# A change to a kernel

A Trainium2 kernel in Tile for eight cores. Each change is traced through the code before it is run; then its result is given, and at the end why.

## The inputs

From the reference program:

~~~python
kernel_name = 'mk_seq_postln_d1_jaxref_r8_fe7d10'
~~~

The reference program's inputs, by name, type and shape, before any split over the cores:

~~~text
L0_attn_x: bfloat16 [2, 1024, 128]
L0_attn_W_in: bfloat16 [128, 512]
L0_attn_conv_w: bfloat16 [256, 1, 4]
L0_attn_conv_b: bfloat16 [256]
L0_attn_W_x: bfloat16 [256, 32]
L0_attn_W_dt: bfloat16 [256, 256]
L0_attn_b_dt: bfloat16 [256]
L0_attn_A_log: bfloat16 [16]
L0_attn_D: bfloat16 [256]
L0_attn_W_out: bfloat16 [256, 128]
L0_ffn_w_g: bfloat16 [128, 8]
L0_ffn_c_fc: bfloat16 [8, 128, 512]
L0_ffn_c_proj: bfloat16 [8, 512, 128]
~~~

## The kernel

This version passes the check below.

~~~python
import contextlib
import concourse.bass as bass
import concourse.tile as tile
from concourse import mybir
A = mybir.AluOpType
F = mybir.ActivationFunctionType
ET = mybir.EngineType
AX = mybir.AxisListType
bf = mybir.dt.bfloat16
f32 = mybir.dt.float32
u32 = mybir.dt.uint32
G8 = [list(range(8))]
NQ = 2
T = 1024 // NQ
H = T // 2
CAP = 640.0
LN_EPS = 1e-5
POOL_B = {0: (1, 4, 5), 1: (1, 3, 5)}
CARRY = (2, 3, 4)
def input_shard_spec():
    return {
        "L0_attn_x": ("core_a", None, None),
        "L0_attn_W_dt": (None, ("core_b", "hbm")),
        "L0_attn_b_dt": (("core_b", "hbm"),),
    }
def kernel(tc, ins, outs):
    nc = tc.nc
    v, s, pl, pe, sp = nc.vector, nc.scalar, nc.gpsimd, nc.tensor, nc.sync
    x, W_in, conv_w, conv_b = (ins["L0_attn_" + k] for k in ("x", "W_in", "conv_w", "conv_b"))
    W_x, W_dt, b_dt, A_log = (ins["L0_attn_" + k] for k in ("W_x", "W_dt", "b_dt", "A_log"))
    Dp, W_out = ins["L0_attn_D"], ins["L0_attn_W_out"]
    w_g, c_fc, c_proj = ins["L0_ffn_w_g"], ins["L0_ffn_c_fc"], ins["L0_ffn_c_proj"]
    out = outs[0]
    with (
        tc.sbuf_pool(name="c", bufs=1) as c,
        tc.sbuf_pool(name="w", bufs=2) as w,
        tc.psum_pool(name="ps", bufs=1) as ps_,
    ):
        def P(tag, shape, dt_=f32, name=None):
            return ps_.tile(shape, dt_, tag=tag, name=name or tag, bufs={"r": 3, "m": 1, "y": 1, "e": 2, "f": 1}[tag])
        wu = c.tile([128, 256], bf, name="wu")
        v.memset(wu[:], 0.0)
        xt = [c.tile([128, 4, 128], bf, name=f"xt{q}") for q in range(NQ)]
        cwb = c.tile([128, 2, 128, 4], bf, name="cwb")
        Wi = c.tile([128, 256], bf, name="Wi")
        sp.dma_start(out=xt[0][:], in_=x[0, 0:T, :].rearrange("(p j) d -> p j d", j=4))
        cwf = conv_w[:].rearrange("c o k -> o (c k)")
        for m in range(2):
            s.dma_start(out=cwb[:, m].rearrange("p c k -> p (c k)"), in_=cwf[:, 512 * m:512 * m + 512].to_broadcast([128, 512]))
        sp.dma_start(out=Wi[:], in_=W_in[:, 0:256])
        sp.dma_start(out=xt[1][:], in_=x[0, T:2 * T, :].rearrange("(p j) d -> p j d", j=4))
        s.preload_act_table_set("silu_and_others")
        cb = c.tile([128, 2], bf, name="cb")
        s.dma_start(out=cb[:], in_=conv_b[:].rearrange("(m p) -> p m", p=128))
        Wd = c.tile([128, 2, 64], bf, name="Wd")
        sp.dma_start(out=Wd[:], in_=W_dt[:].rearrange("(m p) n -> p m n", p=128))
        Wx = c.tile([128, 2, 32], bf, name="Wx")
        sp.dma_start(out=Wx[:], in_=W_x[:].rearrange("(m p) n -> p m n", p=128))
        bd = c.tile([128, 1], bf, name="bd")
        for h in range(2):
            sp.dma_start(out=bd[64 * h:64 * h + 64, :], in_=b_dt[:].unsqueeze(1))
        Al = c.tile([16, 1], bf, name="Al")
        sp.dma_start(out=Al[:], in_=A_log[:].unsqueeze(1))
        Dt = c.tile([128, 2], bf, name="Dt")
        sp.dma_start(out=Dt[:], in_=Dp[:].rearrange("(m p) -> p m", p=128))
        Wf = c.tile([128, 8, 512], bf, name="Wf")
        sp.dma_start(out=Wf[:], in_=c_fc[:].rearrange("e p h -> p e h"))
        Wo = c.tile([128, 4, 128], bf, name="Wo")
        wg = c.tile([128, 8], bf, name="wg")
        Wp = c.tile([128, 8, 4, 128], bf, name="Wp")
        xow = [c.tile([128, 128], bf, name=f"xow{q}") for q in range(NQ)]
        def late_loads():
            sp.dma_start(out=Wp[:], in_=c_proj[:].rearrange("e (p k) d -> p e k d", k=4))
            for h in range(2):
                sp.dma_start(out=Wo[64 * h:64 * h + 64], in_=W_out[:].rearrange("(g p) d -> p g d", p=64))
        pid_v = v.partition_id()
        pid_p = pl.partition_id()
        g_v = v.snap(pid_v % 4)
        b4_v = v.snap((pid_v // 4) * 4)
        g_p = pl.snap(pid_p % 4)
        ones = c.tile([128, 512], bf, name="ones")
        pl.memset(ones[:], 1.0)
        E = c.tile([128, 384], bf, name="E")
        pl.affine_select(E[:], ones[:, 0:384], [[-1, 384]], A.is_equal, 0.0, base=128, channel_multiplier=1)
        ident = E[:, 128:256]
        rep = c.tile([128, 2, 8, 8, 16], bf, name="rep")
        R16 = c.tile([16, 8, 16], bf, name="R16")
        bs = c.tile([128, 8, 64], bf, name="bs")
        bs0 = c.tile([128, 8, 64], bf, name="bs0")
        T3 = c.tile([128, 4, 128], bf, name="T3")
        M8 = c.tile([128, 8, 128], bf, name="M8")
        FB = c.tile([128, 128], bf, name="FB")
        io8 = c.tile([128, 8], u32, name="io8")
        nhalf = c.tile([128, 1], f32, name="nhalf")
        hf = c.tile([128, 1], f32, name="hf")
        ygz = [c.tile([128, 8, 64], bf, name=f"yg{q}") for q in range(NQ)]
        Wk = c.tile([128, 4, 256], bf, name="Wk")
        WBC = c.tile([128, 2, 2, 8, 16], bf, name="WBC")
        sel = c.tile([128, 2, 64], bf, name="sel")
        selD = c.tile([128, 2, 64], bf, name="selD")
        wz = c.tile([128, 64], bf, name="wz")
        Ap = c.tile([128, 1], f32, name="Ap")
        bdf = c.tile([128, 1], f32, name="bdf")
        nbd = c.tile([128, 1], f32, name="nbd")
        c30 = c.tile([128, 1], f32, name="c30")
        eps = c.tile([128, 1], f32, name="eps")
        Apos = c.tile([128, 1], f32, name="Apos")
        xT = c.tile([128, 3 + 1024], bf, name="xT")
        xc = [c.tile([128, 2, T], bf, name=f"xc{q}") for q in range(NQ)]
        zs = c.tile([128, NQ, H], bf, name="zs")
        cbd = c.tile([128, 2, 128], bf, name="cbd")
        Br = [c.tile([128, T], bf, name=f"Br{q}") for q in range(NQ)]
        Cr = [c.tile([128, T], bf, name=f"Cr{q}") for q in range(NQ)]
        dt = [c.tile([128, H], bf, name=f"dt{q}") for q in range(NQ)]
        du = [c.tile([128, H], bf, name=f"du{q}") for q in range(NQ)]
        us = [c.tile([128, 8, 2, H], bf, name=f"us{q}") for q in range(NQ)]
        def warm(n, tag="e", N=256):
            d = P(tag, [128, 512], name="warm")
            for _ in range(n):
                pe.matmul(d[:, 0:N], wu[:, 0:128], wu[:, 0:N], start=True, stop=True)
        def conv_weights(m):
            v.tensor_tensor(Wk[:, :, 128 * m:128 * m + 128].rearrange("p k c -> p c k"), cwb[:, m],
                            Wi[:, 128 * m:128 * m + 128].unsqueeze(2).to_broadcast([128, 128, 4]), A.mult)
        def transpose_x(q):
            tp = P("fy"[q], [128, T], bf, name="tp")
            for j in range(4):
                pe.transpose(tp[:, 128 * j:128 * j + 128], xt[q][:, j, :], ident)
            dst = xT[:, 3 + q * T:3 + (q + 1) * T].rearrange("d (p j) -> d j p", j=4)
            src = tp[:].rearrange("d (j p) -> d j p", j=4)
            if q == 0:
                s.activation(dst, src, F.Copy)
            else:
                v.tensor_copy(dst, src)
        def conv(q):
            for m in range(2):
                ps = P("r", [128, T], name="xcp")
                for k in range(4):
                    pe.matmul(ps[:], Wk[:, k, 128 * m:128 * m + 128], xT[:, q * T + k:q * T + k + T], start=k == 0, stop=False)
                pe.matmul(ps[:], cbd[:, m, :], ones[:], start=False, stop=True)
                s.activation(xc[q][:, m, :], ps[:], F.Silu)
        def conv0():
            for m in range(2):
                for c0, c1 in ((0, H), (H, T)):
                    ps = P("r", [128, T], name="xcp")
                    for k in range(4):
                        pe.matmul(ps[:, c0:c1], Wk[:, k, 128 * m:128 * m + 128], xT[:, k + c0:k + c1], start=k == 0, stop=k == 3)
                    s.activation(xc[0][:, m, c0:c1], ps[:, c0:c1], F.Silu, bias=cb[:, m:m + 1])
        def zgate():
            ps = P("f", [128, NQ, H], name="zp")
            for q in range(NQ):
                for h in range(2):
                    pe.matmul(ps[64 * h:64 * h + 64, q, :], wz[:], xT[:, 3 + q * T + h * H:3 + q * T + (h + 1) * H], start=True, stop=True)
            s.activation(zs[:].rearrange("p q t -> p (q t)"), ps[:].rearrange("p q t -> p (q t)"), F.Silu)
        dtp, up, ex, eL = {}, {}, {}, {}
        def delta_mm(q):
            dtp[q] = P("e", [128, H], name="dtp")
            up[q] = P("e", [128, H], name="up")
            for m in range(2):
                for h in range(2):
                    pe.matmul(dtp[q][64 * h:64 * h + 64, :], Wd[:, m, :], xc[q][:, m, h * H:(h + 1) * H], start=m == 0, stop=m == 1)
            xm = w.tile([128, H], f32, tag="xm", name="xm")
            ex[q] = w.tile([128, H], f32, tag="ex", name="ex")
            if q == 0:
                v.tensor_scalar(xm[:], dtp[q][:], bdf[:], 30.0, A.add, A.min)
                s.activation(ex[q][:], xm[:], F.Exp)
            else:
                s.activation(xm[:], dtp[q][:], F.Relu, bias=nbd[:], scale=-1.0)
                s.activation(ex[q][:], xm[:], F.Exp, bias=c30[:], scale=-1.0)
        def up_mm(q):
            for m in range(2):
                for h in range(2):
                    pe.matmul(up[q][64 * h:64 * h + 64, :], sel[:, m, :], xc[q][:, m, h * H:(h + 1) * H], start=m == 0, stop=m == 1)
        def delta_ln(q):
            eL[q] = w.tile([128, H], f32, tag="L", name="L")
            s.activation(eL[q][:], ex[q][:], F.Ln, bias=1.0)
        def delta_dt(q):
            v.scalar_tensor_tensor(dt[q][:], dtp[q][:], bdf[:], eL[q][:], A.add, A.max)
        def delta_du(q):
            v.tensor_tensor(du[q][:], up[q][:], dt[q][:], A.mult)
        def u_dma(q, js):
            for j in js:
                for h in range(2):
                    k = 64 * h + 8 * j
                    sp.dma_start(out=us[q][:, j, h, :], in_=du[q][k:k + 8, :].unsqueeze(1).to_broadcast([8, 16, H]))
        def bc(q, a):
            dst = (Br, Cr)[a][q]
            ps = P("fm"[a], [128, T], name="bcp")
            for m in range(2):
                pe.matmul(ps[:], WBC[:, m, a].rearrange("p c n -> p (c n)"), xc[q][:, m, :], start=m == 0, stop=m == 1)
            s.activation(dst[:], ps[:], F.Copy)
        at, bt, ht, hct = {}, {}, {}, {}
        yps = {}
        def rep_mm(src, j):
            ps = P("r", [128, T], name="rp")
            for h in range(2):
                pe.matmul(ps[:, h * H:(h + 1) * H], rep[:, h, j].rearrange("k c n -> k (c n)"), src[:], start=True, stop=True)
            return ps
        def rep_a(q, j):
            act_a(q, j, rep_mm(dt[q], j))
        def act_a(q, j, ps):
            at[q, j] = w.tile([128, T], f32, tag="a", name="a", bufs=12)
            s.activation(at[q, j][:], ps[:], F.Exp, scale=Ap[:])
        def rep_u(q, j):
            ps = rep_mm(du[q], j)
            s.activation(us[q][:, j].rearrange("p h t -> p (h t)"), ps[:], F.Copy)
        def emit_b(q, j, src=None):
            t = w.tile([128, T], bf, tag="b", name="b", bufs=8)
            if src is None:
                src = us[q][:, j].rearrange("p h t -> p (h t)")
            (pl if j in POOL_B[q] else v).tensor_tensor(t[:], src, Br[q][:], A.mult)
            bt[q, j] = t
        def emit_scan(q, j):
            t = w.tile([128, T], bf, tag="h", name="hh", bufs=10)
            init = 0.0 if q == 0 or j in CARRY else ht[q - 1, j][:, T - 1:T]
            v.tensor_tensor_scan(t[:], at[q, j][:], bt[q, j][:], init, A.mult, A.add)
            ht[q, j] = t
        def carry(j):
            s.activation(bt[1, j][:, 0:1], ht[0, j][:, T - 1:T], F.Identity, scale=at[1, j][:, 0:1], bias=bt[1, j][:, 0:1])
        def emit_hc(q, j, eng=None):
            t = w.tile([128, T], bf, tag="hc", name="hc", bufs=8)
            (eng or pl).tensor_tensor(t[:], ht[q, j][:], Cr[q][:], A.mult)
            hct[q, j] = t
        def emit_y(q, j):
            if j == 0:
                yps[q] = P("y", [128, H], name="y")
                for m in range(2):
                    for h in range(2):
                        pe.matmul(yps[q][64 * h:64 * h + 64, :], selD[:, m, :], xc[q][:, m, h * H:(h + 1) * H], start=m == 0, stop=False)
            for h in range(2):
                pe.matmul(yps[q][64 * h:64 * h + 64, :], bs[:, j, :], hct[q, j][:, h * H:(h + 1) * H], start=False, stop=j == 7)
        ya = [c.tile([128, 8, 64], bf, name=f"ya{q}") for q in range(NQ)]
        ca = [c.tile([128, 8, 16], bf, name=f"ca{q}") for q in range(NQ)]
        oa = [c.tile([128, 8, 128], bf, name=f"oa{q}") for q in range(NQ)]
        X = {}
        def gate_y(q):
            v.tensor_tensor(ygz[q][:, bass.ds(b4_v, 4), :], yps[q][:].rearrange("p (t s) -> p s t", s=4),
                            zs[:, q, :].rearrange("p (t s) -> p s t", s=4), A.mult)
        def exchange_y(q):
            n = X["cc"].remote_dma_broadcast_einops(ya[q][:], ygz[q][:], remote_sem=X["cc"].sems[q], rearrange="R p S f -> S p R f")
            X["cc"].wait_inc(X["cc"].sems[q], n, acquire=[ya[q][:]])
        def ln_stats(src):
            st = w.tile([128, 6], f32, tag="st", name="st")
            v.bn_stats(st[:], src)
            mv = w.tile([128, 2], f32, tag="mv", name="mv")
            v.bn_aggr(mv[:], st[:])
            rs = w.tile([128, 1], f32, tag="rs", name="rs")
            ve = w.tile([128, 1], f32, tag="ve", name="ve")
            v.tensor_scalar(ve[:], mv[:, 1:2], LN_EPS, None, A.add)
            pl.tensor_tensor(rs[:], ve[:], nhalf[:], A.pow)
            return mv, rs
        def ln_stats_act(q, src):
            st = w.tile([128, 6], f32, tag="st", name="st")
            v.bn_stats(st[:], src)
            if q == 0:
                emit_b(1, 6)
            mv = w.tile([128, 2], f32, tag="mv", name="mv")
            v.bn_aggr(mv[:], st[:])
            rs = w.tile([128, 1], f32, tag="rs", name="rs")
            if q == 0:
                lv = w.tile([128, 1], f32, tag="lv", name="lv")
                s.activation(lv[:], mv[:, 1:2], F.Ln, bias=eps[:])
                s.activation(nmean[:], mv[:, 0:1], F.Copy, scale=-1.0)
                s.activation(rs[:], lv[:], F.Exp, scale=-0.5)
            else:
                s.activation(rs[:], mv[:, 1:2], F.Abs_reciprocal_sqrt, bias=eps[:])
            return mv, rs
        xb = [c.tile([128, 128], bf, name=f"xb{q}") for q in range(NQ)]
        oh = [c.tile([128, 2, 8], bf, name=f"oh{q}") for q in range(NQ)]
        ohp = c.tile([128, NQ, 2, 8], f32, name="ohp")
        pw = [c.tile([128, 2], f32, name=f"pw{q}") for q in range(NQ)]
        xT1 = [c.tile([128, 128], bf, name=f"xT1_{q}") for q in range(NQ)]
        tk, nms, cen = {}, {}, {}
        nmean = c.tile([128, 1], f32, name="nmean")
        def tokens_r(q):
            tk[q] = P("m", [128, 128], name="po")
            pe.matmul(tk[q][:], ident, xow[q][:], start=True, stop=False)
        def tokens_a(q):
            po = tk[q]
            for r in range(8):
                for h in range(2):
                    hs = slice(64 * h, 64 * h + 64)
                    pe.matmul(po[hs, :], ya[q][hs, r, :], Wo[hs, r % 4, :], start=False, stop=r == 7)
            if q == 0:
                rp7 = rep_mm(dt[1], 7)
                emit_scan(1, 2)
            tk[q] = (po,) + ln_stats_act(q, po[:])
            if q == 1:
                cen[q] = w.tile([128, 128], bf, tag="cen", name="cen")
                v.tensor_scalar(cen[q][:], po[:], tk[q][1][:, 0:1], None, A.subtract)
            if q == 0:
                nms["rp7"] = rp7
        def tokens_b(q):
            sx, mv, rs = tk[q]
            if q == NQ - 1:
                dg = w.tile([128, 128], bf, tag="dg", name="dg")
                v.tensor_scalar(dg[:], ident, rs[:], None, A.mult)
                tp = P("y", [128, 128], name="tp1")
                pe.matmul(tp[:], cen[q][:], dg[:], start=True, stop=True)
                pl.tensor_scalar(xb[q][:], cen[q][:], rs[:], None, A.mult)
                tk[q] = tp
                return
            else:
                nm = w.tile([128, 1], f32, tag="nm", name="nm")
                s.activation(nm[:], nmean[:], F.Copy, scale=rs[:])
                s.activation(xb[q][:], sx[:], F.Identity, bias=nm[:], scale=rs[:])
                act_a(1, 7, nms["rp7"])
            tp = P("f", [128, 128], bf, name="tp1")
            pe.transpose(tp[:], xb[q][:], ident)
            tk[q] = tp
        def tokens_c(q):
            if q == NQ - 1:
                v.tensor_copy(xT1[q][:], tk[q][:])
            else:
                s.activation(xT1[q][:], tk[q][:], F.Copy)
        gt = {}
        def gate_l(q):
            lp = gt[q] = P("m", [128, 8], name="lp")
            pe.matmul(lp[:], xT1[q][:], wg[:], start=True, stop=True)
        def gate_max(q):
            tv = gt[q, "v"] = w.tile([128, 8], f32, tag="tv", name="tv")
            v.max(tv[:], gt[q][:])
        def gate_ix(q):
            tv = gt[q, "v"]
            ti = gt[q, "i"] = w.tile([128, 8], u32, tag="ti", name="ti")
            v.max_index(ti[:], tv[:], gt[q][:])
            d = w.tile([128, 1], f32, tag="d", name="d")
            v.tensor_tensor(d[:], tv[:, 0:1], tv[:, 1:2], A.subtract)
            tk[q] = d
        def gate_oh(q):
            v.tensor_tensor(oh[q][:], io8[:].unsqueeze(1).to_broadcast([128, 2, 8]),
                            gt[q, "i"][:, 0:2].unsqueeze(2).to_broadcast([128, 2, 8]), A.is_equal)
        def gate_t(q):
            t = w.tile([128, 1], f32, tag="t", name="t")
            s.activation(t[:], tk[q][:], F.Tanh, scale=0.5)
            tk[q] = t
        def gate_b(q):
            if q == 0:
                for k in range(2):
                    s.activation(pw[q][:, k:k + 1], tk[q][:], F.Identity, bias=hf[:], scale=0.5 - k)
                for k in range(2):
                    s.activation(ohp[:, q, k, :], oh[q][:, k, :], F.Copy, scale=pw[q][:, k:k + 1])
                return
            for k in range(2):
                v.tensor_scalar(pw[q][:, k:k + 1], tk[q][:], 0.5 - k, 0.5, A.mult, A.add)
            v.tensor_tensor(ohp[:, q], oh[q][:], pw[q][:].unsqueeze(2).to_broadcast([128, 2, 8]), A.mult)
        def ffn(q, tags, sizes, after):
            ggs = {}
            eo = {}
            def fc(e):
                split = q == 1 and e in (0, 7)
                pss = []
                for k in range(4):
                    if k == 0 or (k == 2 and (q, e) == (1, 0)):
                        pss.append(P("m" if (q, e) == (1, 2) else "r", [128, 4, 128], name="fp"))
                    pe.matmul(pss[-1][:, k, :], Wf[:, e].rearrange("d (p k) -> d k p", k=4)[:, k, :], xT1[q][:], start=True, stop=True)
                if split:
                    ggs[e] = []
                    for i in range(2):
                        gh = w.tile([128, 2, 128], bf, tag="gh", name="gh", bufs=4)
                        s.activation(gh[:], pss[i % len(pss)][:, 2 * i:2 * i + 2, :], F.Gelu)
                        ggs[e] += [gh[:, 0, :], gh[:, 1, :]]
                else:
                    gg = w.tile([128, 4, 128], bf, tag="gg", name="gg", bufs=5)
                    s.activation(gg[:], pss[0][:], F.Gelu)
                    ggs[e] = [gg[:, k, :] for k in range(4)]
            first = [sum(sizes[:i]) for i in range(len(sizes))]
            def proj(e):
                i = max(i for i in range(len(sizes)) if first[i] <= e)
                if e == first[i]:
                    eo[i] = P(tags[i], [128, sizes[i], 128], name="eo")
                for k in range(4):
                    pe.matmul(eo[i][:, e - first[i], :], ggs[e][k], Wp[:, e, k, :], start=k == 0, stop=k == 3)
            after(-1, eo)
            ahead = 3 + q
            for e in range(ahead):
                fc(e)
                if e == 1 - q:
                    after(-0.7, eo)
            after(-0.5, eo)
            for e in range(8):
                if e + ahead < 8:
                    fc(e + ahead)
                after(e - 0.25, eo)
                proj(e)
                after(e, eo)
            return eo
        def exchange_oh(q):
            n = X["cc"].remote_dma_broadcast_einops(ca[q][:], oh[q][:].rearrange("p k e -> p (k e)"),
                                                    remote_sem=X["cc"].sems[2 + q], repeat="R p f -> S p R f")
            X["cc"].wait_inc(X["cc"].sems[2 + q], n, acquire=[ca[q][:]])
        cnt = {}
        csum = c.tile([128, 2, 16], bf, name="csum")
        def count(q2):
            if q2 == 0:
                cnt["b"] = P("f", [128, NQ, 2, 8], name="base")
            base = cnt["b"]
            first = q2 == 0
            def add(o, m, src, stop=False):
                nonlocal first
                pe.matmul(o, m, src, start=first, stop=stop)
                first = False
            def flat(q):
                return base[:, q].rearrange("p k e -> p (k e)")
            all_ = ones[:, 0:128]
            for r in range(8):
                add(flat(q2), M8[:, r, :], ca[q2][:, r, :])
            if q2 == 1:
                add(flat(0), FB[:], csum[:, 0, :])
                for g in range(2):
                    add(base[:, :, 1, :], all_, csum[:, g, 0:8].unsqueeze(1).to_broadcast([128, NQ, 8]), stop=g == 1)
            else:
                for r in range(8):
                    add(flat(1), all_ if r < 4 else FB[:], ca[q2][:, r, :])
                for r in range(8):
                    add(base[:, :, 1, :], all_, ca[q2][:, r, 0:8].unsqueeze(1).to_broadcast([128, NQ, 8]))
            return base
        def weights():
            base = count(1)
            kw = w.tile([128, 2, 8], f32, tag="kw", name="kw")
            v.scalar_tensor_tensor(kw[:], base[:, 1], CAP, ohp[:, 1], A.is_lt, A.mult)
            k0 = w.tile([128, 2, 8], f32, tag="k0", name="k0")
            v.scalar_tensor_tensor(k0[:], base[:, 0], CAP, oh[0][:], A.is_lt, A.mult)
            wq = w.tile([128, 8], f32, tag="wq", name="wq")
            v.tensor_tensor(wq[:], kw[:, 0, :], kw[:, 1, :], A.add)
            keep = w.tile([128, 2], f32, tag="keep", name="keep")
            v.tensor_reduce(keep[:], k0[:], AX.X, A.add)
            return wq, keep
        S0 = {}
        so0 = c.tile([128, 128], f32, name="so0")
        def choices0(k, e0):
            if e0 == 0:
                S0["mk", k] = c.tile([128, 8, 128], bf, name=f"mk{k}")
            v.tensor_tensor(S0["mk", k][:, e0:e0 + 2, :], S0["eo"][e0 // 2][:],
                            ohp[:, 0, k, e0:e0 + 2].unsqueeze(2).to_broadcast([128, 2, 128]), A.mult)
        def choices_mm(k, e0, n):
            if (k, e0) == (0, 0):
                S0["s"] = P("e", [128, 2, 128], name="S0")
            S0[k] = S0["s"][:, k, :]
            for e in range(e0, e0 + n):
                pe.matmul(S0[k], ident, S0["mk", k][:, e, :], start=k + e == 0, stop=k == 1 and e == 7)
        def finish(q, so_, mv, rs):
            ob = c.tile([128, 128], bf, name=f"ob{q}")
            v.tensor_scalar(ob[:], so_[:], mv[:, 0:1], rs[:], A.subtract, A.mult)
            dst = out[:, q * T:(q + 1) * T, :].rearrange("b (p g) d -> p b (g d)", g=4)
            parts = [slice(0, 64), slice(64, 128)] if q else [slice(0, 128)]
            got = []
            for i, p in enumerate(parts):
                sem = X["cc"].sems[4 + q + i]
                got.append((sem, X["cc"].remote_dma_broadcast_einops(oa[q][p], ob[p], remote_sem=sem, repeat="R p f -> S p R f")))
            for i, p in enumerate(parts):
                X["cc"].wait_inc(*got[i], acquire=[oa[q][p]])
                (pl if q and not i else sp).dma_start(out=dst[p], in_=oa[q][p].rearrange("p (b g) d -> p b (g d)", b=2))
        with tc.manual_schedule(engines={ET.Activation, ET.PE, ET.DVE, ET.Pool, ET.SP}):
            v.memset(xT[:, 0:3], 0.0)
            v.memset(c30[:], 30.0)
            v.memset(eps[:], LN_EPS)
            warm(9)
            transpose_x(0)
            warm(3)
            for m in range(2):
                conv_weights(m)
            v.tensor_copy(R16[:], ident[0:16, 0:16].unsqueeze(1).to_broadcast([16, 8, 16]))
            for m in range(2):
                v.tensor_copy(sel[:, m, :], E[:, bass.ds(g_v * 64 + (128 - 128 * m), 64)])
            for m in range(2):
                v.tensor_copy(WBC[:, m], Wx[:, m, :].rearrange("p (a n) -> p a n", a=2).unsqueeze(2).to_broadcast([128, 2, 8, 16]))
            for m in range(2):
                v.tensor_scalar(cbd[:, m, :], ident, cb[:, m:m + 1], None, A.mult)
            v.tensor_copy(bdf[:], bd[:])
            v.tensor_scalar(nbd[:], bd[:], -1.0, 30.0, A.mult, A.add)
            conv0()
            transpose_x(1)
            for h in range(2):
                r = slice(64 * h, 64 * h + 64)
                pl.tensor_copy(rep[r, h].rearrange("k j c n -> k (j c) n"),
                               ident[r, 64 * h:64 * h + 64].unsqueeze(2).to_broadcast([64, 64, 16]))
                pl.memset(rep[r, 1 - h], 0.0)
            pl.affine_select(bs0[:], ones[:].rearrange("p (j k) -> p j k", j=8), [[128, 8], [-16, 64]], A.is_ge, 0.0,
                             base=0, channel_multiplier=1)
            pl.affine_select(bs[:], bs0[:], [[-128, 8], [16, 64]], A.is_ge, 0.0, base=15, channel_multiplier=-1)
            pl.iota(io8[:], [[1, 8]], base=0, channel_multiplier=0)
            pl.memset(T3[:, 0, :], 0.0)
            for k, op in ((1, A.is_gt), (2, A.is_ge)):
                pl.affine_select(T3[:, k, :], ones[:, 0:128], [[1, 128]], op, 0.0, base=0, channel_multiplier=-1)
            pl.memset(T3[:, 3, :], 1.0)
            pl.memset(nhalf[:], -0.5)
            pl.memset(hf[:], 0.5)
            for q in range(NQ):
                pl.memset(ygz[q][:], 0.0)
            for q in range(NQ):
                pl.tensor_copy(xow[q][:], xt[q][:, bass.ds(g_p, 1), :].rearrange("p o d -> p (o d)"))
            def masks():
                for r in range(8):
                    k = pl.snap((pid_p + (7 - r)) // 8 + pid_p // 4)
                    pl.tensor_copy(M8[:, r, :], T3[:, bass.ds(k + (r < 4), 1), :].rearrange("p o t -> p (o t)"))
                pl.tensor_copy(FB[:], T3[:, bass.ds((pid_p // 4) * 3, 1), :].rearrange("p o t -> p (o t)"))
            s.preload_act_table_set("natural_log_exp_and_others")
            delta_mm(0)
            Aps = P("m", [128, 512], name="Aps")
            pe.matmul(Aps[:, 0:1], R16[:].rearrange("k c n -> k (c n)"), Al[:], start=True, stop=True)
            s.activation(Apos[:], Aps[:, 0:1], F.Exp)
            delta_ln(0)
            bc(0, 0)
            up_mm(0)
            warm(9, "y")
            for m in range(2):
                v.tensor_scalar(selD[:, m, :], sel[:, m, :], Dt[:, m:m + 1], None, A.mult)
            delta_dt(0)
            v.tensor_scalar(Ap[:], Apos[:], -1.0, None, A.mult)
            delta_du(0)
            u_dma(0, range(2, 8))
            late_loads()
            rep_a(0, 0)
            b00 = w.tile([128, T], bf, tag="b", name="b", bufs=8)
            for h, tag in ((0, "r"), (1, "y")):
                ps = P(tag, [128, H], name="rp")
                pe.matmul(ps[:], rep[:, h, 0].rearrange("k c n -> k (c n)"), du[0][:], start=True, stop=True)
                v.tensor_tensor(b00[:, h * H:(h + 1) * H], ps[:], Br[0][:, h * H:(h + 1) * H], A.mult)
            bt[0, 0] = b00
            rep_u(0, 1)
            rep_a(0, 1)
            bc(0, 1)
            xs = contextlib.ExitStack()
            X["cc"] = xs.enter_context(tc.collective(replica_groups=G8, sems=7, shared_outs=[t[:] for t in ya + ca + oa]))
            pl.dma_start(out=wz[:], in_=W_in[:, bass.ds(g_p * 64 + 256, 64)])
            masks()
            emit_b(0, 1)
            pl.dma_start(out=wg[:], in_=w_g[:, :])
            emit_scan(0, 0)
            emit_hc(0, 0)
            for j in range(2, 7):
                rep_a(0, j)
            s.preload_act_table_set("silu_and_others")
            conv(1)
            zgate()
            s.preload_act_table_set("natural_log_exp_and_others")
            emit_scan(0, 1)
            emit_b(0, 2)
            emit_b(0, 3)
            emit_hc(0, 1)
            emit_b(0, 4)
            emit_b(0, 5)
            emit_scan(0, 2)
            emit_hc(0, 2)
            emit_y(0, 0)
            emit_scan(0, 3)
            emit_hc(0, 3)
            emit_y(0, 1)
            emit_scan(0, 4)
            emit_b(0, 6)
            delta_mm(1)
            delta_ln(1)
            rep_a(0, 7)
            up_mm(1)
            warm(6, "m")
            emit_hc(0, 4)
            bc(1, 0)
            emit_y(0, 2)
            emit_scan(0, 5)
            emit_hc(0, 5)
            emit_y(0, 3)
            warm(5, "m")
            emit_scan(0, 6)
            emit_hc(0, 6)
            emit_b(0, 7)
            delta_dt(1)
            delta_du(1)
            u_dma(1, range(3, 8))
            rep_a(1, 0)
            rep_u(1, 0)
            rep_u(1, 1)
            rep_a(1, 1)
            emit_scan(0, 7)
            emit_hc(0, 7)
            emit_b(1, 0)
            emit_b(1, 1)
            emit_scan(1, 0)
            rep_u(1, 2)
            bc(1, 1)
            emit_y(0, 4)
            emit_y(0, 5)
            emit_y(0, 6)
            emit_y(0, 7)
            rep_a(1, 2)
            emit_b(1, 3)
            emit_b(1, 2)
            rep_a(1, 3)
            carry(2)
            rep_a(1, 4)
            rep_a(1, 5)
            carry(3)
            gate_y(0)
            exchange_y(0)
            emit_hc(1, 0)
            emit_scan(1, 1)
            emit_b(1, 4)
            emit_b(1, 5)
            rep_a(1, 6)
            carry(4)
            tokens_r(0)
            tokens_a(0)
            warm(8, "e")
            emit_y(1, 0)
            emit_hc(1, 1)
            tokens_b(0)
            warm(4, "e")
            tokens_c(0)
            s.preload_act_table_set("gelu_and_others")
            emit_scan(1, 3)
            emit_b(1, 7)
            emit_hc(1, 2)
            emit_hc(1, 3)
            def after0(e, eo):
                if e == -1:
                    gate_l(0)
                    emit_scan(1, 4)
                    emit_scan(1, 5)
                    gate_max(0)
                    emit_hc(1, 4)
                    emit_scan(1, 6)
                    gate_ix(0)
                    gate_oh(0)
                    emit_hc(1, 5)
                    exchange_oh(0)
                    emit_hc(1, 6)
                    emit_scan(1, 7)
                    emit_hc(1, 7, v)
                if e == -0.5:
                    emit_y(1, 1)
                    emit_y(1, 2)
                    warm(2, "f")
                if e == 0:
                    gate_t(0)
                    gate_b(0)
                if e == 0:
                    emit_y(1, 3)
                if e == 2:
                    emit_y(1, 4)
                    emit_y(1, 5)
                if e == 2.75:
                    emit_y(1, 6)
                    emit_y(1, 7)
                    S0["eo"] = eo
                    choices0(0, 0)
                    gate_y(1)
                    exchange_y(1)
            ffn(0, "eerr", (2, 2, 2, 2), after0)
            s.preload_act_table_set("abs_reciprocal_sqrt_and_small")
            choices0(1, 0)
            choices0(0, 2)
            choices0(1, 2)
            choices0(0, 4)
            choices0(1, 4)
            choices0(0, 6)
            tokens_r(1)
            tokens_a(1)
            count(0)
            choices_mm(0, 0, 4)
            choices_mm(1, 0, 4)
            s.preload_act_table_set("gelu_and_others")
            tokens_b(1)
            choices_mm(0, 4, 4)
            choices_mm(1, 4, 2)
            choices0(1, 6)
            choices_mm(1, 6, 2)
            tokens_c(1)
            wts = {}
            def after(e, eo):
                if e == -1:
                    gate_l(1)
                    gate_max(1)
                    gate_ix(1)
                    gate_oh(1)
                    exchange_oh(1)
                if e == -0.7:
                    gate_t(1)
                if e == -0.5:
                    gate_b(1)
                    with nc.allow_low_precision("counts of at most 4"):
                        v.tensor_reduce(csum[:], ca[1][:].rearrange("p (g r) f -> p g f r", g=2), AX.X, A.add)
                if e == 0:
                    wts["w"] = weights()
            eo1 = ffn(1, "yefrr", (2, 2, 2, 1, 1), after)
            wq, keep = wts["w"]
            mup = [c.tile([128, n, 128], bf, name=f"mu{i}") for i, n in enumerate((2, 2, 2, 1, 1))]
            mus = [mup[e // 2][:, e % 2, :] if e < 6 else mup[e - 3][:, 0, :] for e in range(8)]
            def mul(i):
                v.tensor_tensor(mup[i][:], eo1[i][:], wq[:, 2 * i:2 * i + 2].unsqueeze(2).to_broadcast([128, 2, 128]), A.mult)
            def mu1(e):
                v.tensor_scalar(mus[e], eo1[e - 3][:, 0, :], wq[:, e:e + 1], None, A.mult)
            def rstd(mv):
                rs = w.tile([128, 1], f32, tag="rs", name="rs")
                s.activation(rs[:], mv[:, 1:2], F.Abs_reciprocal_sqrt, bias=eps[:])
                return rs
            s.preload_act_table_set("abs_reciprocal_sqrt_and_small")
            t = w.tile([128, 128], f32, tag="t0", name="t0")
            mv, st = {}, {}
            for q in range(NQ):
                st[q] = w.tile([128, 6], f32, tag="st", name="st")
                mv[q] = w.tile([128, 2], f32, tag="mv", name="mv")
            v.scalar_tensor_tensor(t[:], S0[0], keep[:, 0:1], xb[0][:], A.mult, A.add)
            mul(0)
            v.scalar_tensor_tensor(so0[:], S0[1], keep[:, 1:2], t[:], A.mult, A.add)
            v.bn_stats(st[0][:], so0[:])
            mul(1)
            v.bn_aggr(mv[0][:], st[0][:])
            rs0 = w.tile([128, 1], f32, tag="rs", name="rs")
            ve = w.tile([128, 1], f32, tag="ve", name="ve")
            pl.tensor_scalar(ve[:], mv[0][:, 1:2], LN_EPS, None, A.add)
            pl.tensor_tensor(rs0[:], ve[:], nhalf[:], A.pow)
            mul(2)
            mu1(6)
            mu1(7)
            finish(0, so0, mv[0], rs0)
            so1 = P("m", [128, 128], name="so")
            pe.matmul(so1[:], ident, xb[1][:], start=True, stop=False)
            for e in range(8):
                pe.matmul(so1[:], ident, mus[e], start=False, stop=e == 7)
            v.bn_stats(st[1][:], so1[:])
            v.bn_aggr(mv[1][:], st[1][:])
            rs1 = rstd(mv[1])
            finish(1, so1, mv[1], rs1)
            xs.close()
~~~

## The check

Each version is built for the chip and then run in the instruction-level simulator with its race detector on. The run must end, and the outputs must be finite and agree with the reference within bounds. A version can fail by a data race, a semaphore race, a deadlock, NaN or inf, wrong values, a read of memory that it has not written, or a refusal by the build. The simulator fills memory that was never written with NaN and refuses most reads of bytes that still belong to an earlier tile. Tile gives a tile its slot at its first write; tiles of one tag take their slots in the order in which the code first writes them, while other ready work may be reordered; a deadlock over slots is found when the kernel is built.

## Change 1, to the kernel above

~~~diff
--- before.py
+++ after.py
@@ -15,7 +15,7 @@
 H = T // 2
 CAP = 640.0
 LN_EPS = 1e-5
-POOL_B = {0: (1, 4, 5), 1: (1, 3, 5)}
+POOL_B = {0: (1, 4, 5), 1: (2, 3, 5)}
 CARRY = (2, 3, 4)
 def input_shard_spec():
     return {
@@ -573,9 +573,10 @@
             emit_scan(0, 7)
             emit_hc(0, 7)
             emit_b(1, 0)
+            emit_scan(1, 0)
             emit_b(1, 1)
-            emit_scan(1, 0)
             rep_u(1, 2)
+            emit_b(1, 2)
             bc(1, 1)
             emit_y(0, 4)
             emit_y(0, 5)
@@ -583,7 +584,6 @@
             emit_y(0, 7)
             rep_a(1, 2)
             emit_b(1, 3)
-            emit_b(1, 2)
             rep_a(1, 3)
             carry(2)
             rep_a(1, 4)
@@ -637,6 +637,8 @@
                 if e == 2:
                     emit_y(1, 4)
                     emit_y(1, 5)
+                if e == 6:
+                    tokens_r(1)
                 if e == 2.75:
                     emit_y(1, 6)
                     emit_y(1, 7)
@@ -652,7 +654,6 @@
             choices0(0, 4)
             choices0(1, 4)
             choices0(0, 6)
-            tokens_r(1)
             tokens_a(1)
             count(0)
             choices_mm(0, 0, 4)
~~~

### Trace

1. The hunks in order.
- `POOL_B[1]` goes from `(1, 3, 5)` to `(2, 3, 5)`: `emit_b(1, 1)` moves Pool to DVE and `emit_b(1, 2)` DVE to Pool (tag "b", `us[1]`, `Br[1]`).
- `emit_scan(1, 0)` now precedes `emit_b(1, 1)`, and `emit_b(1, 2)` follows `rep_u(1, 2)`, before `bc(1, 1)`.
- The old `emit_b(1, 2)` after `emit_b(1, 3)` is gone.
- `after0` gains `if e == 6: tokens_r(1)` (tag "m", one buffer), and the old call before `tokens_a(1)` is gone.

2. Operand legality of the engine swap. `tensor_tensor(t[:], src, Br[q][:], A.mult)` has bf16 SBUF operands `us[1][:, j]` viewed as [128, 512], `Br[1]` and `t`. The Trainium skill bars GpSimd from PSUM; none is involved. Each Q7 core reads the partitions it owns.

3. Does `emit_b(1, 2)` read `us[1][:, 2]` too early? `u_dma(1, range(3, 8))` omits j=2; its writer is `rep_u(1, 2)`, whose ACT copy is the line immediately before. `Br[1]` comes from `bc(1, 0)`, traced before `emit_y(0, 2)`. For `emit_b(1, 1)`, `rep_u(1, 1)` still precedes. Both writers are traced first, so the dependency exists.

4. Tag "b", 8 slots. First writes are (0,0), (0,1) through (0,7), then (1,0), (1,1), now (1,2), (1,3), then (1,4), (1,5). Tile (1,0) needs the slot of (0,0), (1,1) that of (0,1), (1,2) that of (0,2) and (1,3) that of (0,3). Their readers `emit_scan(0, 0..3)` all stand earlier on DVE. The later (1,6) and (1,7) follow scans (0,6) and (0,7). All those scans are already issued, so no slot wait points forward.

5. Engine queues around the moves. DVE runs `emit_scan(0, 7)`, b(1,0), scan(1,0), b(1,1), then `gate_y(0)` and scan(1,1). Scan(1,0) reads a(1,0), b(1,0) and `ht[0, 0][:, T-1:T]`. The "h" tag has 10 slots: eight for q=0, then (1,0) and (1,1); scan(1,2), the eleventh, takes h(0,0) and comes later in `tokens_a(0)`. That order is unchanged.

6. Pool runs hc(0,7), b(1,2), b(1,3), then the exchange and hc(1,0). Could b(1,2) block a cycle? It waits for ACT `rep_u(1, 2)`, which waits for PE matmuls on `du[1]` and a free "r" slot. Those slots are drained by earlier ACT instructions. ACT reaches `carry(2)` later and waits for b(1,2). Neither `rep_u(1, 2)` nor its predecessors wait on a Pool instruction behind b(1,2), so no loop forms.

7. `carry(2)` rewrites `bt[1, 2][:, 0:1]` on ACT. Inputs: `ht[0, 2]`, `at[1, 2]` from `rep_a(1, 2)`, and b(1,2). All are traced earlier; `emit_scan(1, 2)` inside `tokens_a(0)` comes after. The producer is now Pool, an ordinary tracked cross-engine write then read then write. The chain b, carry, scan is intact.

8. `tokens_r(1)` in `after0`. The values passed by `ffn(0)` are -1, -0.7, -0.5, then -0.25, 0, up to 6.75, 7; 6 occurs once, after `proj(6)`. So `tk[1]` is allocated exactly once, before `tokens_a(1)`.

9. Bank "m" at that point. Its prior tile is `lp` from `gate_l(0)`, read by `gate_max(0)` and `gate_ix(0)`, both on DVE in the e=-1 call. They precede everything DVE does on later projections, so release cannot depend on PE after `proj(6)`. The `fc` line uses "m" only for (1,2).

10. Does anything take or write bank "m" between the open group and `tokens_a(1)`? After e=6 only `proj(7)` on tag "r" runs on PE, then DVE `choices0`. PSUM has 3+1+1+2+1 = 8 tiles of one bank each, so "m" stands alone. The start=True matmul covers 128 partitions and clears that bank's bits; the later matmuls at `hs` with start=False accumulate there. No other `first_mm` intrudes. `xow[1]` was copied by Pool long before.

11. After `tokens_a(1)`, `gate_l(1)` takes "m" once the po readers, `bn_stats` and the `cen` subtraction, finish, both already traced. Semaphores of the collective are untouched by any hunk.

12. Weighing: the riskiest new access is Pool's read of `us[1][:, 2]` feeding `carry(2)`, closed by `rep_u(1, 2)` on the preceding line. The early open group in "m" is closed by `gate_ix(0)` preceding it and no other "m" tile intervening. The forecast is a pass.

Verdict before the run: it passes the check (chance of passing: 91 in 100).

### Result

The version passed the check.

## Why change 1 passed

A near version read memory that it had not written, or went out of bounds:

~~~text
concourse.bass_interp.WorkerFailure: Worker process crashed during simulation: 1 (exit code 1), 2 (exit code 1), 3 (exit code 1), 4 (exit code 1), 5 (exit code 1), 6 (exit code 1), 7 (exit code 1), 8 (exit code 1)
Worker 1 raised RuntimeError: Attempt to read data for sbuf tensor us1_180 (id: 62) accessed memory that's uninitialized
(The other workers' errors are in this exception's `raised`, and on stderr.)
~~~

From that version to this one:

~~~diff
--- before.py
+++ after.py
@@ -576,6 +576,6 @@
             emit_scan(1, 0)
             emit_b(1, 1)
+            rep_u(1, 2)
             emit_b(1, 2)
-            rep_u(1, 2)
             bc(1, 1)
             emit_y(0, 4)
~~~

The riskiest place was the Pool multiply `emit_b(1, 2)`, moved up beside the line that fills its source. With `src=None` it reads `us[q][:, j]`, here slice 2 of `us1`. `u_dma(1, range(3, 8))` fills slices 3 to 7, so slices 0, 1 and 2 come only from `rep_u(1, 0)`, `rep_u(1, 1)` and `rep_u(1, 2)`. In this version `rep_u(1, 2)` stands directly before `emit_b(1, 2)`. Tile therefore sees the ACT write before the Pool read and orders the two engines.

The near version swaps just these two lines. Its read had no earlier writer to depend on, and the message reports an uninitialised read of `us1_180`. The message names the tensor, not the slice. Slice 2 follows from the code, because the writers of every other slice of `us1` precede their readers in both versions.

The rule comes from the code and the message: a tracked read is ordered after a write traced before it, and the simulator refuses a multiply's read of bytes never written.

The other new risk, the earlier `tokens_r(1)`, holds. Tag "m" has one buffer, its previous tile `lp` is last read in `gate_ix(0)`, and no other "m" tile comes before `tokens_a(1)`.

On a chip. No chip run of this version is shown, and a pass in the simulator leaves that open.

The trace in hindsight. Step 3 decided it: `u_dma(1, range(3, 8))` skips slice 2, so `rep_u(1, 2)` must be traced first. The near version's message confirms that dependence. The recounts agree: 8 "b" slots with (1, 2) following (0, 2), 10 "h" slots with scan (1, 2) the eleventh tile, 3+1+1+2+1 = 8 PSUM tiles, and `after0` called once with 6. The pass also settles the slot doubts of steps 4 to 6, at the build, and, for the simulator only, their wait-cycle doubts and the early "m" group of steps 8 to 10. No step rested on left-out lines.

To carry over. When a multiply moves earlier in a Tile kernel whose source tile is filled slice by slice from different places, list which call writes the slice it reads and confirm that call is still traced before it.
